# A change to a kernel

A Trainium2 kernel in Tile for eight cores. Each change is traced through the code before it is run; then its result is given, and at the end why.

## The inputs

From the reference program:

~~~python
kernel_name = 'mk_flamingo_gated_d1_seqx_r4_0554d2'
~~~

The reference program's inputs, by name, type and shape, before any split over the cores:

~~~text
x: bfloat16 [8, 256, 256]
ctx_768: bfloat16 [8, 120, 192]
g_xattn: bfloat16 [1]
g_ffn: bfloat16 [1]
L0_xattn_Wq: bfloat16 [256, 512]
L0_xattn_Wk: bfloat16 [192, 512]
L0_xattn_Wv: bfloat16 [192, 512]
L0_xattn_Wout: bfloat16 [512, 256]
L0_xattn_bout: bfloat16 [256]
L0_ffn_gate_w: bfloat16 [256, 8]
L0_ffn_w_gate: bfloat16 [8, 256, 512]
L0_ffn_w_up: bfloat16 [8, 256, 512]
L0_ffn_w_down: bfloat16 [8, 512, 256]
L0_ffn_ws_gate: bfloat16 [256, 512]
L0_ffn_ws_up: bfloat16 [256, 512]
L0_ffn_ws_down: bfloat16 [512, 256]
~~~

## The kernel

This version passes the check below.

~~~python
import concourse.bass as bass
from concourse import mybir
from concourse.libnrt import PhysicalAddress, get_dma_mask_from_physical, logical_to_physical_core_id
from concourse.masks import make_identity
F32 = mybir.dt.float32
BF16 = mybir.dt.bfloat16
ACT = mybir.ActivationFunctionType
ALU = mybir.AluOpType
AX = mybir.AxisListType
HEADS = 8
NCTX = 120
LN_EPS = 1e-5
TOPK_EPS = 1e-20
CAP = 128
def input_shard_spec():
    cores = ("core_a", "core_b", "hbm")
    return {"x": (cores, None, None), "ctx_768": (cores, None, None)}
def kernel(tc, ins, outs):
    nc = tc.nc
    out = outs[0]
    x = ins["x"]
    ctx = ins["ctx_768"]
    from contextlib import ExitStack
    with ExitStack() as es:
        cp = es.enter_context(tc.sbuf_pool(name="const", bufs=1))
        wp = es.enter_context(tc.sbuf_pool(name="work", bufs=1))
        hp = es.enter_context(tc.sbuf_pool(name="hid", bufs=3))
        pp = es.enter_context(tc.psum_pool(name="ps", bufs=6))
        yp = es.enter_context(tc.psum_pool(name="yps", bufs=1))
        def bank(dt=F32):
            n = 512 if dt == F32 else 1024
            return pp.tile([128, n], dt, name="bank", tag="bank")
        xs = cp.tile([128, 2, 256], BF16, name="xs")
        nc.sync.dma_start(out=xs[:], in_=x[0].rearrange("(p t) h -> p t h", t=2))
        cs = cp.tile([NCTX, 192], BF16, name="cs")
        nc.scalar.dma_start(out=cs[:], in_=ctx[0])
        wk = cp.tile([96, 2, 512], BF16, name="wk")
        nc.sync.dma_start(out=wk[:], in_=ins["L0_xattn_Wk"].rearrange("(p c) n -> p c n", c=2))
        wq = cp.tile([128, 2, 512], BF16, name="wq")
        nc.scalar.dma_start(out=wq[:], in_=ins["L0_xattn_Wq"].rearrange("(p c) n -> p c n", c=2))
        nc.scalar.preload_act_table_set("natural_log_exp_and_others")
        gx = cp.tile([128, 2], BF16, name="gx")
        nc.sync.dma_start(out=gx[:, 0:1], in_=ins["g_xattn"][:].partition_broadcast(128))
        nc.sync.dma_start(out=gx[:, 1:2], in_=ins["g_ffn"][:].partition_broadcast(128))
        wv = cp.tile([96, 2, 512], BF16, name="wv")
        nc.sync.dma_start(out=wv[:], in_=ins["L0_xattn_Wv"].rearrange("(p c) n -> p c n", c=2))
        bo = cp.tile([1, 256], BF16, name="bo")
        nc.sync.dma_start(out=bo[:], in_=ins["L0_xattn_bout"][:].unsqueeze(0))
        wo = cp.tile([128, 4, 256], BF16, name="wo")
        nc.sync.dma_start(out=wo[:], in_=ins["L0_xattn_Wout"].rearrange("(k p) n -> p k n", p=128))
        gw = cp.tile([128, 2, 8], BF16, name="gw")
        nc.sync.dma_start(out=gw[:], in_=ins["L0_ffn_gate_w"].rearrange("(p c) e -> p c e", c=2))
        WG, WU, WD = [], [], []
        srcs = [("L0_ffn_ws_gate", "L0_ffn_ws_up", "L0_ffn_ws_down", None)] + [
            ("L0_ffn_w_gate", "L0_ffn_w_up", "L0_ffn_w_down", e) for e in range(8)
        ]
        for i, (g, u, d, e) in enumerate(srcs):
            sel = (lambda n: ins[n] if e is None else ins[n][e])
            tg = cp.tile([128, 2, 512], BF16, name=f"wg{i}")
            nc.sync.dma_start(out=tg[:], in_=sel(g).rearrange("(p c) n -> p c n", c=2))
            tu = cp.tile([128, 2, 512], BF16, name=f"wu{i}")
            nc.sync.dma_start(out=tu[:], in_=sel(u).rearrange("(p c) n -> p c n", c=2))
            td = cp.tile([128, 4, 256], BF16, name=f"wd{i}")
            nc.sync.dma_start(out=td[:], in_=sel(d).rearrange("(p c) n -> p c n", c=4))
            WG.append(tg), WU.append(tu), WD.append(td)
        order = es.enter_context(ExitStack())
        order.enter_context(
            tc.manual_schedule(
                engines={mybir.EngineType.PE, mybir.EngineType.Activation, mybir.EngineType.DVE, mybir.EngineType.Pool}
            )
        )
        ident = cp.tile([128, 128], BF16, name="ident")
        make_identity(nc, ident[:])
        ones = cp.tile([128, 128], BF16, name="ones")
        nc.vector.memset(ones[:], 1.0)
        eps = cp.tile([128, 1], F32, name="eps")
        nc.vector.memset(eps[:], LN_EPS)
        kbd = cp.tile([128, 4, 2, NCTX], BF16, name="kbd")
        nc.vector.memset(kbd[:], 0.0)
        vx = cp.tile([NCTX, 8, 65], BF16, name="vx")
        nc.vector.memset(vx[:, :, 64:65], 1.0)
        upper = cp.tile([128, 128], BF16, name="upper")
        nc.gpsimd.memset(upper[:], 1.0)
        nc.gpsimd.affine_select(
            out=upper[:], in_=upper[:], compare_op=ALU.is_gt, fill=0.0, base=0, pattern=[[1, 128]], channel_multiplier=-1
        )
        ioti = cp.tile([128, 256], mybir.dt.int32, name="ioti")
        nc.gpsimd.iota(ioti[:], pattern=[[1, 256]], base=1, channel_multiplier=0)
        iot = cp.tile([128, 256], BF16, name="iot")
        nc.gpsimd.tensor_copy(iot[:], ioti[:])
        euler = cp.tile([128, 16], F32, name="euler")
        nc.gpsimd.memset(euler[:], 2.718281828459045)
        every = cp.tile([128, 7, 2, 256], BF16, name="every")
        nc.gpsimd.memset(every[:], 0.0)
        po = [yp.tile([128, 512], F32, name=f"po{t}", tag=f"yb{t}") for t in range(2)]
        def warm(n):
            for _ in range(n):
                nc.tensor.matmul(po[1][:, 256:384], ones[:], ones[:], start=True, stop=True, skip_group_check=True)
        warm(24)
        pc = bank(BF16)
        pcv = pc[:96, 0:240].rearrange("p (c n) -> p c n", c=2)
        for c in range(2):
            nc.tensor.transpose(pcv[:, c, :], cs[:, c::2], ident[:NCTX, :NCTX])
        st1 = wp.tile([128, 2, 6], F32, name="st1")
        mv1 = wp.tile([128, 2, 2], F32, name="mv1")
        rs1 = wp.tile([128, 2], F32, name="rs1")
        for t in range(2):
            nc.vector.bn_stats(out=st1[:, t, :], in_=xs[:, t, :])
        for t in range(2):
            nc.vector.bn_aggr(out=mv1[:, t, :], in_=st1[:, t, :])
        cT = cp.tile([96, 2, NCTX], BF16, name="cT")
        nc.vector.tensor_copy(cT[:], pcv)
        nc.scalar.activation(rs1[:], mv1[:, :, 1], ACT.Ln, bias=eps[:])
        nc.scalar.activation(rs1[:], rs1[:], ACT.Exp, scale=-0.5)
        xn = wp.tile([128, 2, 256], BF16, name="xn")
        for t in range(2):
            nc.vector.tensor_scalar(
                xn[:, t, :], xs[:, t, :], mv1[:, t, 0:1], rs1[:, t : t + 1], ALU.subtract, ALU.mult
            )
        warm(5)
        pks = [bank(), bank()]
        for m in range(4):
            pkv = pks[m // 2][:, 0:240].rearrange("p (m n) -> p m n", m=2)
            for c in range(2):
                nc.tensor.matmul(pkv[:, m % 2, :], wk[:, c, m * 128 : (m + 1) * 128], cT[:, c, :], start=(c == 0), stop=(c == 1))
        def kcopy(m2, eng):
            pkv = pks[m2][:, 0:240].rearrange("p (m n) -> p m n", m=2)
            eng(kbd[0:64, 2 * m2 : 2 * m2 + 2, 0, :], pkv[0:64])
            eng(kbd[64:128, 2 * m2 : 2 * m2 + 2, 1, :], pkv[64:128])
        kcopy(0, nc.scalar.copy)
        warm(2)
        xT = wp.tile([128, 2, 256], BF16, name="xT")
        pxs = [bank(BF16), bank(BF16)]
        for t in range(2):
            for c in range(2):
                nc.tensor.transpose(pxs[c][:, t * 128 : (t + 1) * 128], xn[:, t, c::2], ident[:])
        nc.vector.tensor_copy(xT[:, 0, :], pxs[0][:, 0:256])
        nc.scalar.copy(xT[:, 1, :], pxs[1][:, 0:256])
        kcopy(1, nc.vector.tensor_copy)
        qT = wp.tile([128, 4, 256], BF16, name="qT")
        pqs = [bank(), bank()]
        for k in range(4):
            for c in range(2):
                nc.tensor.matmul(
                    pqs[k // 2][:, (k % 2) * 256 : (k % 2 + 1) * 256], wq[:, c, k * 128 : (k + 1) * 128], xT[:, c, :],
                    start=(c == 0), stop=(c == 1),
                )
        for g in range(2):
            nc.scalar.mul(qT[:, 2 * g : 2 * g + 2, :], pqs[g][:].rearrange("p (m n) -> p m n", m=2), 0.125)
        tgc = wp.tile([128, 2], F32, name="tgc")
        tg2 = cp.tile([128, 2], F32, name="tg2")
        tgb = wp.tile([1, 256], BF16, name="tgb")
        nc.vector.tensor_scalar(tgc[:], gx[:], 30.0, -30.0, ALU.min, ALU.max)
        nc.scalar.activation(tgc[:], tgc[:], ACT.Exp, scale=2.0)
        nc.vector.tensor_scalar(tgc[:], tgc[:], 1.0, None, ALU.add)
        nc.vector.reciprocal(tgc[:], tgc[:])
        nc.vector.tensor_scalar(tg2[:], tgc[:], -2.0, 1.0, ALU.mult, ALU.add)
        negm = wp.tile([128, 2, 8], BF16, name="negm")
        eT = wp.tile([NCTX, 2, 8, 128], BF16, name="eT")
        att = wp.tile([128, 2, 512], BF16, name="att")
        rsum = wp.tile([128, 2, 8], F32, name="rsum")
        aT = wp.tile([128, 2, 4, 128], BF16, name="aT")
        pst, pav, pat = {}, {}, {}
        def maxes(t, g):
            psim = bank()
            for pr in range(2):
                k = g * 2 + pr
                nc.tensor.matmul(
                    psim[:, pr * 240 : (pr + 1) * 240], qT[:, k, t * 128 : (t + 1) * 128],
                    kbd[:, k].rearrange("p a n -> p (a n)"), start=True, stop=True,
                )
            nc.vector.tensor_reduce(
                out=negm[:, t, g * 4 : g * 4 + 4], in_=psim[:, 0:480].rearrange("p (h n) -> p h n", h=4),
                axis=AX.X, op=ALU.max, negate=True,
            )
        def sims(t, g):
            pst[t, g] = bank()
            for j in range(4):
                k, a = g * 2 + j // 2, j % 2
                nc.tensor.matmul(
                    pst[t, g][:NCTX, j * 128 : (j + 1) * 128], kbd[:, k, a, :], qT[:, k, t * 128 : (t + 1) * 128],
                    start=(j == 0), stop=False, skip_group_check=True,
                )
        def exps(t, g):
            for j in range(4):
                h = g * 4 + j
                nc.tensor.matmul(
                    pst[t, g][:NCTX, j * 128 : (j + 1) * 128], negm[:, t, h : h + 1].to_broadcast([128, NCTX]), ident[:],
                    start=False, stop=(j == 3), skip_group_check=True,
                )
            nc.scalar.activation(
                eT[:, t, g * 4 : g * 4 + 4, :], pst[t, g][:NCTX, :].rearrange("p (h n) -> p h n", h=4), ACT.Exp
            )
        def av(t, g):
            pav[t, g] = bank()
            for j in range(4):
                h = g * 4 + j
                nc.tensor.matmul(pav[t, g][:, j * 65 : (j + 1) * 65], eT[:, t, h, :], vx[:, h, :], start=True, stop=True)
        def norm(t, g):
            v = pav[t, g][:, 0:260].rearrange("p (h d) -> p h d", h=4)
            r = rsum[:, t, g * 4 : g * 4 + 4]
            nc.vector.reciprocal(r, v[:, :, 64])
            nc.vector.tensor_tensor(
                att[:, t, g * 256 : (g + 1) * 256].rearrange("p (h d) -> p h d", h=4),
                v[:, :, 0:64], r.unsqueeze(2).to_broadcast([128, 4, 64]), ALU.mult,
            )
        def att_t(t, g):
            pat[t, g] = bank(BF16)
            for k in range(2):
                kk = 2 * g + k
                nc.tensor.transpose(pat[t, g][:, k * 128 : (k + 1) * 128], att[:, t, kk * 128 : (kk + 1) * 128], ident[:])
        def att_copy(t, g, eng):
            eng(aT[:, t, 2 * g : 2 * g + 2, :], pat[t, g][:, 0:256].rearrange("p (k n) -> p k n", k=2))
        def wout(t, g):
            for k in range(2 * g, 2 * g + 2):
                nc.tensor.matmul(
                    po[t][:, 0:256], aT[:, t, k, :], wo[:, k, :], start=False, stop=(k == 3), skip_group_check=True
                )
        maxes(0, 0)
        maxes(0, 1)
        pv = bank()
        for c in range(2):
            nc.tensor.matmul(pv[:NCTX, :], cT[:, c, :], wv[:, c, :], start=(c == 0), stop=(c == 1))
        sims(0, 0)
        nc.scalar.activation(
            vx[:, :, 0:64], pv[:NCTX, :].rearrange("p (h d) -> p h d", h=8), ACT.Copy, scale=tg2[:NCTX, 0:1]
        )
        sims(0, 1)
        maxes(1, 0)
        exps(0, 0)
        maxes(1, 1)
        exps(0, 1)
        sims(1, 0)
        sims(1, 1)
        pgs = bank()
        for c in range(2):
            nc.tensor.matmul(pgs[:, 0:8], ones[:], gw[:, c, :], start=(c == 0), stop=(c == 1))
        for t in range(2):
            nc.tensor.matmul(po[t][:, 0:256], ident[:], xs[:, t, :], start=True, stop=False, skip_group_check=True)
        av(0, 0)
        exps(1, 0)
        av(0, 1)
        exps(1, 1)
        norm(0, 0)
        norm(0, 1)
        att_t(0, 0)
        att_copy(0, 0, nc.scalar.copy)
        av(1, 0)
        att_t(0, 1)
        att_copy(0, 1, nc.scalar.copy)
        av(1, 1)
        norm(1, 0)
        norm(1, 1)
        nc.vector.tensor_scalar(tgb[:], bo[:], tg2[0:1, 0:1], None, ALU.mult)
        wout(0, 0)
        att_t(1, 0)
        att_copy(1, 0, nc.scalar.copy)
        wout(0, 1)
        nc.tensor.matmul(po[0][:, 0:256], ones[0:1, :], tgb[:], start=False, stop=True, skip_group_check=True)
        att_t(1, 1)
        att_copy(1, 1, nc.scalar.copy)
        nc.tensor.matmul(po[1][:, 0:256], ones[0:1, :], tgb[:], start=False, stop=False, skip_group_check=True)
        wout(1, 0)
        wout(1, 1)
        h1 = wp.tile([128, 2, 256], BF16, name="h1")
        l1 = wp.tile([128, 2, 256], BF16, name="l1")
        x2 = wp.tile([128, 2, 256], BF16, name="x2")
        st2 = wp.tile([128, 2, 6], F32, name="st2")
        mv2 = wp.tile([128, 2, 2], F32, name="mv2")
        rs2 = wp.tile([128, 2], F32, name="rs2")
        hrs = wp.tile([128, 2], F32, name="hrs")
        nmr = wp.tile([128, 1], F32, name="nmr")
        gws = wp.tile([128, 2, 8], F32, name="gws")
        gwc = wp.tile([128, 2, 2, 8], BF16, name="gwc")
        def stats2(t):
            nc.vector.bn_stats(out=st2[:, t, :], in_=po[t][:, 0:256])
            nc.vector.bn_aggr(out=mv2[:, t, :], in_=st2[:, t, :])
        def rstd2(t):
            nc.scalar.activation(rs2[:, t : t + 1], mv2[:, t, 1:2], ACT.Ln, bias=eps[:])
            nc.scalar.activation(rs2[:, t : t + 1], rs2[:, t : t + 1], ACT.Exp, scale=-0.5)
        def high(t):
            nc.scalar.copy(h1[:, t, :], po[t][:, 0:256])
        def low(t):
            nc.vector.tensor_tensor(l1[:, t, :], po[t][:, 0:256], h1[:, t, :], ALU.subtract)
        def transposed(src, t, dst, eng):
            ps = bank(BF16)
            for c in range(2):
                nc.tensor.transpose(ps[:, c * 128 : (c + 1) * 128], src[:, t, c::2], ident[:])
            eng(dst[:, :, t * 128 : (t + 1) * 128], ps[:, 0:256].rearrange("p (c n) -> p c n", c=2))
        h1T = wp.tile([128, 2, 256], BF16, name="h1T")
        l1T = wp.tile([128, 2, 256], BF16, name="l1T")
        x2T = wp.tile([128, 2, 256], BF16, name="x2T")
        for c in range(2):
            nc.vector.scalar_tensor_tensor(gws[:, c, :], pgs[:, 0:8], -1.0 / 256.0, gw[:, c, :], ALU.mult, ALU.add)
        nc.vector.tensor_copy(gwc[:, 0], gws[:])
        stats2(0)
        high(0)
        rstd2(0)
        nc.vector.tensor_tensor(gwc[:, 1], gws[:], gwc[:, 0], ALU.subtract)
        low(0)
        nc.vector.tensor_scalar(x2[:, 0, :], po[0][:, 0:256], mv2[:, 0, 0:1], rs2[:, 0:1], ALU.subtract, ALU.mult)
        stats2(1)
        high(1)
        rstd2(1)
        transposed(x2, 0, x2T, nc.scalar.copy)
        transposed(h1, 0, h1T, nc.scalar.copy)
        low(1)
        nc.vector.tensor_scalar(x2[:, 1, :], po[1][:, 0:256], mv2[:, 1, 0:1], rs2[:, 1:2], ALU.subtract, ALU.mult)
        nc.gpsimd.tensor_scalar(hrs[:], rs2[:], 0.5, None, ALU.mult)
        y = bank()[:].rearrange("p (t n) -> p t n", t=2)
        nc.tensor.matmul(y[:, 0, :], ident[:], h1[:, 0, :], start=True, stop=False, skip_group_check=True)
        nc.tensor.matmul(y[:, 0, :], ident[:], l1[:, 0, :], start=False, stop=False, skip_group_check=True)
        transposed(h1, 1, h1T, nc.scalar.copy)
        transposed(l1, 0, l1T, nc.vector.tensor_copy)
        transposed(l1, 1, l1T, nc.vector.tensor_copy)
        for src in (h1, l1):
            nc.tensor.matmul(y[:, 1, :], ident[:], src[:, 1, :], start=False, stop=False, skip_group_check=True)
        transposed(x2, 1, x2T, nc.vector.tensor_copy)
        junk = wp.tile([128, 1], F32, name="junk")
        nc.scalar.activation(junk[:], h1T[:, 0, 255:256], ACT.Silu)
        pr_ = bank()
        prv = pr_[:, 0:16].rearrange("p (t e) -> p t e", t=2)
        ppos = bank()
        gbank, ubank = [bank(), bank()], [bank(), bank()]
        sp = yp.tile([128, 512], F32, name="sp", tag="yb0")
        yop = yp.tile([128, 512], F32, name="yop", tag="yb1")
        sgs, hids = {}, {}
        def activate(key, b):
            sgs[key] = hp.tile([128, 512], BF16, name="sg", tag="sg")
            nc.scalar.activation(sgs[key][:], gbank[b][:], ACT.Silu)
        def product(key, b):
            hids[key] = hp.tile([128, 512], BF16, name="hd", tag="hd")
            nc.vector.tensor_tensor(hids[key][:], ubank[b][:], sgs[key][:], ALU.mult)
        def shared_product(key, b, half):
            if half == 0:
                hids[key] = hp.tile([128, 512], BF16, name="hd", tag="hd")
            o = slice(half * 256, (half + 1) * 256)
            nc.vector.scalar_tensor_tensor(
                hids[key][:, o], ubank[b][:, o], tg2[:, 1:2], sgs[key][:, o], ALU.mult, ALU.mult
            )
        def shared_mm(half, ps, w):
            for j in range(2):
                for c in range(2):
                    nc.tensor.matmul(
                        ps[:, j * 256 : (j + 1) * 256], w[:, c, half * 2 + j :: 4], x2T[:, c, :], start=(c == 0), stop=(c == 1)
                    )
        for t in range(2):
            terms = [(h1T, 0), (h1T, 1), (l1T, 0)]
            for i, (src, part) in enumerate(terms):
                for c in range(2):
                    nc.tensor.matmul(
                        prv[:, t, :], src[:, c, t * 128 : (t + 1) * 128], gwc[:, part, c, :],
                        start=(i == 0 and c == 0), stop=(i == 2 and c == 1),
                    )
        shared_mm(0, gbank[0], WG[0])
        activate("s0", 0)
        shared_mm(0, ubank[0], WU[0])
        mx = wp.tile([128, 2, 8], F32, name="mx")
        mr = wp.tile([128, 2, 8], F32, name="mr")
        for t in range(2):
            nc.vector.max(out=mx[:, t, :], in_=prv[:, t, :])
        nc.vector.memset(mx[:, :, 2:8], 3.0e38)
        for t in range(2):
            nc.vector.match_replace(out=mr[:, t, :], in_to_replace=mx[:, t, :], in_values=prv[:, t, :], imm_value=-3.0e38)
        mask = wp.tile([128, 2, 8], BF16, name="mask")
        nc.vector.tensor_tensor(mask[:], mr[:], prv, ALU.not_equal)
        dl = wp.tile([128, 2, 8], F32, name="dl")
        nc.vector.tensor_tensor(dl[:], prv, mx[:, :, 0:1].to_broadcast([128, 2, 8]), ALU.subtract)
        pposv = ppos[:, 0:16].rearrange("p (t e) -> p t e", t=2)
        nc.tensor.matmul(pposv[:, 0, :], upper[:], mask[:, 0, :], start=True, stop=True)
        nc.tensor.matmul(pposv[:, 1, :], ones[:], mask[:, 0, :], start=True, stop=False)
        nc.tensor.matmul(pposv[:, 1, :], upper[:], mask[:, 1, :], start=False, stop=True)
        for t in range(2):
            nc.tensor.matmul(ppos[0:1, 32:40], ones[:, 0:1], mask[:, t, :], start=(t == 0), stop=(t == 1))
        slot = wp.tile([128, 2, 8], F32, name="slot")
        nc.vector.scalar_tensor_tensor(slot[:], pposv, 1.0, mask[:], ALU.add, ALU.mult)
        cnt = wp.tile([1, 8], mybir.dt.int32, name="cnt")
        nc.vector.tensor_scalar(cnt[:], ppos[0:1, 32:40], float(CAP), 1.0, ALU.min, ALU.max)
        tot = wp.tile([1, 9], mybir.dt.int32, name="tot")
        G = cp.tile([128, 8, 2, CAP], BF16, name="G")
        def onehot(e):
            for t in range(2):
                nc.vector.tensor_scalar(G[:, e, t, :], iot[:, 0:CAP], slot[:, t, e : e + 1], None, ALU.is_equal)
        onehot(0)
        shared_mm(1, gbank[1], WG[0])
        activate("s1", 1)
        shared_mm(1, ubank[1], WU[0])
        for half in range(2):
            shared_product("s0", 0, half)
        onehot(1)
        for half in range(2):
            shared_product("s1", 1, half)
        nc.vector.tensor_copy(tot[:, 0:8], ppos[0:1, 32:40])
        nc.vector.tensor_reduce(out=tot[:, 8:9], in_=ppos[0:1, 32:40], axis=AX.X, op=ALU.max)
        th = wp.tile([128, 2, 8], F32, name="th")
        for t in range(2):
            nc.scalar.activation(th[:, t, :], dl[:, t, :], ACT.Tanh, scale=hrs[:, t : t + 1])
        pd = wp.tile([128, 2, 8], F32, name="pd")
        pe_ = wp.tile([128, 2, 8], F32, name="pe")
        nc.gpsimd.tensor_scalar(pd[:], th[:], -1.0, 1.0, ALU.mult, ALU.add)
        nc.vector.reciprocal(pd[:], pd[:])
        nc.vector.scalar_tensor_tensor(pe_[:], th[:], 1.0, pd[:], ALU.add, ALU.mult)
        pm = wp.tile([128, 2, 8], F32, name="pm")
        nc.gpsimd.tensor_tensor(pm[:], pe_[:], mask[:], ALU.mult)
        onehot(2)
        ss = wp.tile([128, 2, 2], F32, name="ss")
        nc.vector.tensor_reduce(out=ss[:, 0, :], in_=pe_[:], axis=AX.X, op=ALU.add)
        nc.vector.tensor_reduce(out=ss[:, 1, :], in_=pm[:], axis=AX.X, op=ALU.add)
        den = wp.tile([128, 2], F32, name="den")
        nc.vector.scalar_tensor_tensor(den[:], ss[:, 0, :], TOPK_EPS, ss[:, 1, :], ALU.mult, ALU.add)
        rd = wp.tile([128, 2], F32, name="rd")
        nc.vector.reciprocal(rd[:], den[:])
        wt = wp.tile([128, 2, 8], F32, name="wt")
        nc.vector.scalar_tensor_tensor(
            wt[:], pm[:], tg2[:, 1:2], rd[:].unsqueeze(2).to_broadcast([128, 2, 8]), ALU.mult, ALU.mult
        )
        D = cp.tile([128, 8, 2, 128], BF16, name="D")
        for e in range(8):
            for t in range(2):
                nc.gpsimd.tensor_scalar(D[:, e, t, :], ident[:], wt[:, t, e : e + 1], None, ALU.mult)
        xgp = bank()
        xgs, ssb, yos = {}, {}, {}
        def shared_down(half):
            hd = hids[f"s{half}"]
            for j in range(2):
                m = half * 2 + j
                for t in range(2):
                    nc.tensor.matmul(
                        y[:, t, :], hd[:, j * 256 + t * 128 : j * 256 + (t + 1) * 128], WD[0][:, m, :],
                        start=False, stop=False, skip_group_check=True,
                    )
        def load_widths():
            _, ns = nc.values_load_multi_w_load_instructions(
                cnt[0:1, 0:8], engines=[mybir.EngineType.PE], min_val=1, max_val=CAP,
                skip_runtime_bounds_check_because="cnt is clamped to 1 .. CAP when it is written",
            )
            regs = [nc.tensor.shape_register(e) for e in range(8)]
            for e in range(0, 8, 4):
                nc.tensor.move_shape(regs[e : e + 4], [[(1, n)] for n in ns[e : e + 4]])
            return regs
        def gather(e, dynamic=True):
            for c in range(2):
                for t in range(2):
                    o, r = xgp[:, c * CAP : (c + 1) * CAP], G[:, e, t, :]
                    if dynamic:
                        o, r = o.shape_from_register(widths[e]), r.shape_from_register(widths[e])
                    nc.tensor.matmul(o, x2[:, t, c::2], r, start=(t == 0), stop=(t == 1), skip_group_check=True)
            xgs[e] = hp.tile([128, 2, CAP], BF16, name="xg", tag="xg")
            nc.scalar.copy(xgs[e][:], xgp[:, 0 : 2 * CAP].rearrange("p (c n) -> p c n", c=2))
        def gate_up(e):
            b = e % 2
            for ps, w in ((gbank[b], WG[e + 1]), (ubank[b], WU[e + 1])):
                for m in range(4):
                    for c in range(2):
                        nc.tensor.matmul(
                            ps[:, m * CAP : (m + 1) * CAP].shape_from_register(widths[e]), w[:, c, m::4],
                            xgs[e][:, c, :].shape_from_register(widths[e]),
                            start=(c == 0), stop=(c == 1), skip_group_check=True,
                        )
            activate(e, b)
        def scatter_weights(e):
            for t in range(2):
                nc.tensor.matmul(sp[:CAP, t * 128 : (t + 1) * 128], G[:, e, t, :], D[:, e, t, :], start=True, stop=True)
            ssb[e] = hp.tile([128, 2, 128], BF16, name="ssb", tag="ssb")
            nc.vector.tensor_copy(ssb[e][:CAP], sp[:CAP, 0:256].rearrange("p (t n) -> p t n", t=2))
        def down(e):
            for m in range(4):
                nc.tensor.matmul(
                    yop[:CAP, 0:256], hids[e][:, m * CAP : (m + 1) * CAP], WD[e + 1][:, m, :], start=(m == 0), stop=(m == 3)
                )
            yos[e] = hp.tile([128, 256], BF16, name="yo", tag="yo")
            nc.scalar.copy(yos[e][:CAP], yop[:CAP, 0:256])
        def scatter(e, last=False):
            for t in range(2):
                nc.tensor.matmul(
                    y[:, t, :], ssb[e][:CAP, t, :], yos[e][:CAP, :], start=False, stop=last, skip_group_check=True
                )
        nc.tensor.matmul(xgp[:, 0 : 2 * CAP], ident[:], x2T[:, 0, 0 : 2 * CAP], start=True, stop=True, skip_group_check=True)
        gather(0, dynamic=False)
        widths = load_widths()
        shared_down(0)
        for i in range(8):
            gate_up(i)
            if i + 1 < 8:
                gather(i + 1)
            if i == 0:
                shared_down(1)
            if i + 3 < 8:
                onehot(i + 3)
            if i >= 2:
                scatter_weights(i - 2)
            if i >= 1:
                down(i - 1)
            if i >= 3:
                scatter(i - 3)
            product(i, i % 2)
        scatter_weights(6)
        scatter(5)
        scatter_weights(7)
        down(7)
        scatter(6)
        scatter(7, last=True)
        trio = [mybir.EngineType.PE, mybir.EngineType.Activation, mybir.EngineType.DVE]
        bounded = "counts of 256 tokens"
        most = nc.values_load(tot[0:1, 8:9], engines=trio, min_val=0, max_val=256, skip_runtime_bounds_check_because=bounded)
        order.close()
        def rest(e):
            g2 = hp.tile([128, 2, 128], BF16, name="g2", tag="g2")
            for t in range(2):
                nc.vector.tensor_scalar(g2[:, t, :], iot[:, CAP : CAP + 128], slot[:, t, e : e + 1], None, ALU.is_equal)
            for c in range(2):
                for t in range(2):
                    nc.tensor.matmul(xgp[:, c * 128 : (c + 1) * 128], x2[:, t, c::2], g2[:, t, :], start=(t == 0), stop=(t == 1))
            xg = hp.tile([128, 2, 128], BF16, name="xg2", tag="xg2")
            nc.scalar.copy(xg[:], xgp[:, 0:256].rearrange("p (c n) -> p c n", c=2))
            for ps, w in ((gbank[0], WG[e + 1]), (ubank[0], WU[e + 1])):
                for m in range(4):
                    for c in range(2):
                        nc.tensor.matmul(
                            ps[:, m * 128 : (m + 1) * 128], w[:, c, m::4], xg[:, c, :], start=(c == 0), stop=(c == 1)
                        )
            sg = hp.tile([128, 512], BF16, name="sg", tag="sg")
            nc.scalar.activation(sg[:], gbank[0][:], ACT.Silu)
            hd = hp.tile([128, 512], BF16, name="hd", tag="hd")
            nc.vector.tensor_tensor(hd[:], ubank[0][:], sg[:], ALU.mult)
            for t in range(2):
                nc.tensor.matmul(sp[:, t * 128 : (t + 1) * 128], g2[:, t, :], D[:, e, t, :], start=True, stop=True)
            sb = hp.tile([128, 2, 128], BF16, name="ssb", tag="ssb")
            nc.vector.tensor_copy(sb[:], sp[:, 0:256].rearrange("p (t n) -> p t n", t=2))
            for m in range(4):
                nc.tensor.matmul(
                    yop[:, 0:256], hd[:, m * 128 : (m + 1) * 128], WD[e + 1][:, m, :], start=(m == 0), stop=(m == 3)
                )
            yo = hp.tile([128, 256], BF16, name="yo", tag="yo")
            nc.scalar.copy(yo[:], yop[:, 0:256])
            for t in range(2):
                nc.tensor.matmul(y[:, t, :], sb[:, t, :], yo[:], start=False, stop=True, skip_group_check=True)
        with tc.If(most > CAP, preferred_fallthrough_block=False):
            for e in range(8):
                n = nc.values_load(
                    tot[0:1, e : e + 1], engines=trio, min_val=0, max_val=256, skip_runtime_bounds_check_because=bounded
                )
                with tc.If(n > CAP):
                    rest(e)
        ob = wp.tile([128, 2, 256], BF16, name="ob")
        with tc.collective(replica_groups=[list(range(8))], shared_outs=[every[:]], sems=2) as cc:
            for t in range(2):
                (nc.vector.tensor_copy if t else nc.scalar.copy)(ob[:, t, :], y[:, t, :])
            for arm in tc.SwitchCoreId([mybir.EngineType.Pool], n=128):
                rank = arm.logical % 8
                base = arm.logical - rank
                root = logical_to_physical_core_id(base, arm.node_id_4)
                if rank:
                    dst = PhysicalAddress.from_phys(root, node_id=arm.node_id_4)
                    for t in range(2):
                        cc.remote_dma(
                            every[:, rank - 1, t, :], ob[:, t, :], remote_sem=cc.sems[t],
                            pid=dst.pnc, routing_id=dst.rid,
                            dma_engine_mask=get_dma_mask_from_physical(arm.pa.phys, root),
                        )
                else:
                    inc = 0
                    for r in range(1, 8):
                        src = logical_to_physical_core_id(base + r, arm.node_id_4)
                        inc += bin(get_dma_mask_from_physical(src, root)).count("1")
                    cc.wait_entry_barrier(synchronizes=[every[:]])
                    for t in range(2):
                        cc.wait_inc(cc.sems[t], inc, acquire=[every[:, :, t, :]])
        ov = out.rearrange("r (p t) h -> p r t h", t=2)
        for t in range(2):
            nc.sync.dma_start(out=ov[:, 0, t, :], in_=ob[:, t, :])
            nc.scalar.dma_start(out=ov[:, 1:8, t, :], in_=every[:, :, t, :])
~~~

## The check

Each version is built for the chip and then run in the instruction-level simulator with its race detector on. The run must end, and the outputs must be finite and agree with the reference within bounds. A version can fail by a data race, a semaphore race, a deadlock, NaN or inf, wrong values, a read of memory that it has not written, or a refusal by the build. The simulator fills memory that was never written with NaN and refuses most reads of bytes that still belong to an earlier tile. Tile gives a tile its slot at its first write; tiles of one tag take their slots in the order in which the code first writes them, while other ready work may be reordered; a deadlock over slots is found when the kernel is built. The race detector takes semaphore waits and drains, with what follows from them, as order. Queue order serves between TensorE's matmuls and transposes, except in the row-tile case below; on another engine it does not order a compute instruction's write after an earlier compute instruction's read, whatever the distance. It also counts as data races, when nothing orders them, two engines on one PSUM bank and 32-partition quadrant, reads included; two matmuls from different row tiles of one tiling mode into one bank and quadrant; and two Pool instructions in which different Q7 cores both read or both write the same 16 partitions, the cores being counted from each operand's start partition. A wait on an engine's compute instruction covers its earlier compute instructions. Most reads of SBUF or PSUM bytes last written under another tensor's name are refused, padding included.

## Change 1, to the kernel above

~~~diff
--- before.py
+++ after.py
@@ -26,6 +26,7 @@
         wp = es.enter_context(tc.sbuf_pool(name="work", bufs=1))
         hp = es.enter_context(tc.sbuf_pool(name="hid", bufs=3))
         pp = es.enter_context(tc.psum_pool(name="ps", bufs=6))
+        rp = es.enter_context(tc.sbuf_pool(name="rest", bufs=1))
         yp = es.enter_context(tc.psum_pool(name="yps", bufs=1))
         def bank(dt=F32):
             n = 512 if dt == F32 else 1024
@@ -137,6 +138,9 @@
         nc.vector.tensor_copy(xT[:, 0, :], pxs[0][:, 0:256])
         nc.scalar.copy(xT[:, 1, :], pxs[1][:, 0:256])
         kcopy(1, nc.vector.tensor_copy)
+        tgc = wp.tile([128, 2], F32, name="tgc")
+        nc.vector.tensor_scalar(tgc[:], gx[:], 30.0, -30.0, ALU.min, ALU.max)
+        nc.scalar.activation(tgc[:], tgc[:], ACT.Exp, scale=2.0)
         qT = wp.tile([128, 4, 256], BF16, name="qT")
         pqs = [bank(), bank()]
         for k in range(4):
@@ -145,16 +149,13 @@
                     pqs[k // 2][:, (k % 2) * 256 : (k % 2 + 1) * 256], wq[:, c, k * 128 : (k + 1) * 128], xT[:, c, :],
                     start=(c == 0), stop=(c == 1),
                 )
-        for g in range(2):
-            nc.scalar.mul(qT[:, 2 * g : 2 * g + 2, :], pqs[g][:].rearrange("p (m n) -> p m n", m=2), 0.125)
-        tgc = wp.tile([128, 2], F32, name="tgc")
         tg2 = cp.tile([128, 2], F32, name="tg2")
         tgb = wp.tile([1, 256], BF16, name="tgb")
-        nc.vector.tensor_scalar(tgc[:], gx[:], 30.0, -30.0, ALU.min, ALU.max)
-        nc.scalar.activation(tgc[:], tgc[:], ACT.Exp, scale=2.0)
         nc.vector.tensor_scalar(tgc[:], tgc[:], 1.0, None, ALU.add)
         nc.vector.reciprocal(tgc[:], tgc[:])
         nc.vector.tensor_scalar(tg2[:], tgc[:], -2.0, 1.0, ALU.mult, ALU.add)
+        for g in range(2):
+            nc.scalar.mul(qT[:, 2 * g : 2 * g + 2, :], pqs[g][:].rearrange("p (m n) -> p m n", m=2), 0.125)
         negm = wp.tile([128, 2, 8], BF16, name="negm")
         eT = wp.tile([NCTX, 2, 8, 128], BF16, name="eT")
         att = wp.tile([128, 2, 512], BF16, name="att")
@@ -241,6 +242,13 @@
         exps(1, 0)
         av(0, 1)
         exps(1, 1)
+        gws = wp.tile([128, 2, 8], F32, name="gws")
+        gwc = wp.tile([128, 2, 2, 8], BF16, name="gwc")
+        nc.vector.tensor_scalar(tgb[:], bo[:], tg2[0:1, 0:1], None, ALU.mult)
+        for c in range(2):
+            nc.vector.scalar_tensor_tensor(gws[:, c, :], pgs[:, 0:8], -1.0 / 256.0, gw[:, c, :], ALU.mult, ALU.add)
+        nc.vector.tensor_copy(gwc[:, 0], gws[:])
+        nc.vector.tensor_tensor(gwc[:, 1], gws[:], gwc[:, 0], ALU.subtract)
         norm(0, 0)
         norm(0, 1)
         att_t(0, 0)
@@ -251,7 +259,6 @@
         av(1, 1)
         norm(1, 0)
         norm(1, 1)
-        nc.vector.tensor_scalar(tgb[:], bo[:], tg2[0:1, 0:1], None, ALU.mult)
         wout(0, 0)
         att_t(1, 0)
         att_copy(1, 0, nc.scalar.copy)
@@ -270,8 +277,6 @@
         rs2 = wp.tile([128, 2], F32, name="rs2")
         hrs = wp.tile([128, 2], F32, name="hrs")
         nmr = wp.tile([128, 1], F32, name="nmr")
-        gws = wp.tile([128, 2, 8], F32, name="gws")
-        gwc = wp.tile([128, 2, 2, 8], BF16, name="gwc")
         def stats2(t):
             nc.vector.bn_stats(out=st2[:, t, :], in_=po[t][:, 0:256])
             nc.vector.bn_aggr(out=mv2[:, t, :], in_=st2[:, t, :])
@@ -290,18 +295,14 @@
         h1T = wp.tile([128, 2, 256], BF16, name="h1T")
         l1T = wp.tile([128, 2, 256], BF16, name="l1T")
         x2T = wp.tile([128, 2, 256], BF16, name="x2T")
-        for c in range(2):
-            nc.vector.scalar_tensor_tensor(gws[:, c, :], pgs[:, 0:8], -1.0 / 256.0, gw[:, c, :], ALU.mult, ALU.add)
-        nc.vector.tensor_copy(gwc[:, 0], gws[:])
         stats2(0)
         high(0)
         rstd2(0)
-        nc.vector.tensor_tensor(gwc[:, 1], gws[:], gwc[:, 0], ALU.subtract)
-        low(0)
+        stats2(1)
         nc.vector.tensor_scalar(x2[:, 0, :], po[0][:, 0:256], mv2[:, 0, 0:1], rs2[:, 0:1], ALU.subtract, ALU.mult)
-        stats2(1)
         high(1)
         rstd2(1)
+        low(0)
         transposed(x2, 0, x2T, nc.scalar.copy)
         transposed(h1, 0, h1T, nc.scalar.copy)
         low(1)
@@ -475,6 +476,9 @@
                 nc.tensor.matmul(
                     y[:, t, :], ssb[e][:CAP, t, :], yos[e][:CAP, :], start=False, stop=last, skip_group_check=True
                 )
+        trio = [mybir.EngineType.PE, mybir.EngineType.Activation, mybir.EngineType.DVE]
+        bounded = "counts of 256 tokens"
+        most = nc.values_load(tot[0:1, 8:9], engines=trio, min_val=0, max_val=256, skip_runtime_bounds_check_because=bounded)
         nc.tensor.matmul(xgp[:, 0 : 2 * CAP], ident[:], x2T[:, 0, 0 : 2 * CAP], start=True, stop=True, skip_group_check=True)
         gather(0, dynamic=False)
         widths = load_widths()
@@ -493,25 +497,20 @@
                 down(i - 1)
             if i >= 3:
                 scatter(i - 3)
+            if i == 7:
+                scatter_weights(6)
+                scatter_weights(7)
             product(i, i % 2)
-        scatter_weights(6)
         scatter(5)
-        scatter_weights(7)
-        down(7)
         scatter(6)
-        scatter(7, last=True)
-        trio = [mybir.EngineType.PE, mybir.EngineType.Activation, mybir.EngineType.DVE]
-        bounded = "counts of 256 tokens"
-        most = nc.values_load(tot[0:1, 8:9], engines=trio, min_val=0, max_val=256, skip_runtime_bounds_check_because=bounded)
-        order.close()
         def rest(e):
-            g2 = hp.tile([128, 2, 128], BF16, name="g2", tag="g2")
+            g2 = rp.tile([128, 2, 128], BF16, name="g2", tag="g2")
             for t in range(2):
                 nc.vector.tensor_scalar(g2[:, t, :], iot[:, CAP : CAP + 128], slot[:, t, e : e + 1], None, ALU.is_equal)
             for c in range(2):
                 for t in range(2):
                     nc.tensor.matmul(xgp[:, c * 128 : (c + 1) * 128], x2[:, t, c::2], g2[:, t, :], start=(t == 0), stop=(t == 1))
-            xg = hp.tile([128, 2, 128], BF16, name="xg2", tag="xg2")
+            xg = rp.tile([128, 2, 128], BF16, name="xg2", tag="xg2")
             nc.scalar.copy(xg[:], xgp[:, 0:256].rearrange("p (c n) -> p c n", c=2))
             for ps, w in ((gbank[0], WG[e + 1]), (ubank[0], WU[e + 1])):
                 for m in range(4):
@@ -519,19 +518,19 @@
                         nc.tensor.matmul(
                             ps[:, m * 128 : (m + 1) * 128], w[:, c, m::4], xg[:, c, :], start=(c == 0), stop=(c == 1)
                         )
-            sg = hp.tile([128, 512], BF16, name="sg", tag="sg")
+            sg = rp.tile([128, 512], BF16, name="sg", tag="rsg")
             nc.scalar.activation(sg[:], gbank[0][:], ACT.Silu)
-            hd = hp.tile([128, 512], BF16, name="hd", tag="hd")
+            hd = rp.tile([128, 512], BF16, name="hd", tag="rhd")
             nc.vector.tensor_tensor(hd[:], ubank[0][:], sg[:], ALU.mult)
             for t in range(2):
                 nc.tensor.matmul(sp[:, t * 128 : (t + 1) * 128], g2[:, t, :], D[:, e, t, :], start=True, stop=True)
-            sb = hp.tile([128, 2, 128], BF16, name="ssb", tag="ssb")
+            sb = rp.tile([128, 2, 128], BF16, name="ssb", tag="rssb")
             nc.vector.tensor_copy(sb[:], sp[:, 0:256].rearrange("p (t n) -> p t n", t=2))
             for m in range(4):
                 nc.tensor.matmul(
                     yop[:, 0:256], hd[:, m * 128 : (m + 1) * 128], WD[e + 1][:, m, :], start=(m == 0), stop=(m == 3)
                 )
-            yo = hp.tile([128, 256], BF16, name="yo", tag="yo")
+            yo = rp.tile([128, 256], BF16, name="yo", tag="ryo")
             nc.scalar.copy(yo[:], yop[:, 0:256])
             for t in range(2):
                 nc.tensor.matmul(y[:, t, :], sb[:, t, :], yo[:], start=False, stop=True, skip_group_check=True)
@@ -542,6 +541,9 @@
                 )
                 with tc.If(n > CAP):
                     rest(e)
+        down(7)
+        scatter(7, last=True)
+        order.close()
         ob = wp.tile([128, 2, 256], BF16, name="ob")
         with tc.collective(replica_groups=[list(range(8))], shared_outs=[every[:]], sems=2) as cc:
             for t in range(2):
~~~

### Trace

1. The diff, hunk by hunk.
 - New SBUF pool `rp`, `bufs=1`.
 - `tgc` clamp and Exp move ahead of the q matmuls; the rest of the `tg2` chain moves ahead of the `qT` muls.
 - `gws`, `gwc` and `tgb` are computed after `exps(1, 1)`; their old places are deleted.
 - `stats2(1)` moves before the `x2[:, 0, :]` op, and `low(0)` after `rstd2(1)`.
 - `most` is loaded before the first `xgp` matmul.
 - `scatter_weights(6)` and `(7)` move into trip i=7, before `product`.
 - `down(7)`, `scatter(7)` and `order.close()` move after the `tc.If` block.
 - `rest` takes its tiles from `rp`, with tags g2, xg2, rsg, rhd, rssb, ryo.

2. Space. One copy of each `rp` tile costs 512 (g2) + 512 (xg2) + 1024 (sg) + 1024 (hd) + 512 (sb) + 512 (yo) = 4096 bytes per partition. `hp` loses tags g2 and xg2, 2 × 3 × 512 = 3072. Growth is 1024 bytes, which is small. PSUM stays at 6 + 2 = 8 banks.

3. The `tgc` hunk. Is anything read before it is written? `gx` comes from two DMAs at the top. The clamp writes `tgc` on VectorE, Exp rewrites it on ScalarE, then add, reciprocal and the `tg2` op follow in program order. The first reader of `tg2` is the `vx` activation, `scale=tg2[:NCTX, 0:1]`, much later. `qT` is first read in `maxes(0, 0)`, after the muls. The muls still read `pqs` after their matmuls. Each cross-engine edge runs forward in program order, so per-engine program order cannot form a cycle here.

4. The router-weight hunk. `pgs` is written by `nc.tensor.matmul(pgs[:, 0:8], ones[:], gw[:, c, :], ...)` before `av(0, 0)`, so the moved `scalar_tensor_tensor` reads written columns. It has one PSUM input and one SBUF input, and the PSUM page of the Trainium skill allows one PSUM tensor input per VectorE instruction. `gws` is fully written by c=0,1 before `gwc[:, 0]`, and that before `gwc[:, 1]`. `tgb` reads `bo` and `tg2`, both earlier, and its first reader is the K=1 matmul into `po[0]`, later. Both `gws` and `gwc` are declared just before their first write.

5. Could the moved `pgs` reads upset the six "bank" slots? No tile of tag "bank" changes its place in the first-write order: `pgs`, `pav[0,0]`, `pav[0,1]`, `pat` and so on follow as before. `pgs` now loses its last reader earlier, so its slot frees earlier. A later tile waiting on that slot waits on less than before. Moving VectorE work ahead of `norm(0, 0)` delays it only; the moved work needs neither att nor any later bank.

6. The second normalisation. `stats2(1)` reads `po[1]`, whose last matmul is in `wout(1, 1)`, earlier. `x2[:, 0, :]` reads `mv2[:, 0]` and `rs2[:, 0:1]`, from `stats2(0)` and `rstd2(0)`, both still ahead. `low(0)` reads `h1[:, 0]` from `high(0)`. Readers of `l1[:, 0]`, namely the y matmul and `transposed(l1, 0, ...)`, come later. Does VectorE now meet ScalarE on one bank, such as `high(1)` with `stats2(1)` on `po[1]`? They are accesses to one tile by two engines, and the bank tracker serialises same-bank pairs. `sp` and `yop` take the slots of `po[0]` and `po[1]`; all po readers still precede their first writes.

7. `most`. It reads `tot[0:1, 8:9]`, written by the VectorE `tensor_reduce` before `th`, so the bytes exist under that name. Nothing rewrites `tot`. The value now stays in a register on three engines through the expert loop, beside the width registers on TensorE: one more live value. The printed lines give no register limit, so no fault follows.

8. Loop trips. For i=0: gate_up(0), gather(1), shared_down(1), onehot(3), product(0), unchanged. For i=3: scatter_weights(1), down(2), scatter(0), unchanged. For i=7: gate_up(7), scatter_weights(5), down(6), scatter(4), then scatter_weights(6) and (7), product(7).
 Are three "ssb" slots enough? `ssb[5]` takes the slot of `ssb[2]`, read by scatter(2) at i=5. `ssb[6]` takes that of `ssb[3]`, read by scatter(3) at i=6. `ssb[7]` takes that of `ssb[4]`, whose reader scatter(4) stands just before at i=7. The live tiles are then 5, 6, 7, exactly three, and no release lies ahead of its taker.
 `sp` is refilled for 6 and 7 only after the VectorE copy of the previous contents. `G[:, 7]` was written at i=4 by onehot(7). `D` is complete earlier on Pool.

9. What crosses the `If`? `hids[7]` (tag hd), `ssb[7]` (tag ssb) and `y`. Would `rest` overwrite or wait on them? Its tiles are now in `rp` under other tags, so no hp slot is asked for while 7 is live. Had they stayed in hp, eight conditional bodies would have rotated through live slots; the pool closes that. Within `rp`, with `bufs=1`, the g2 of expert e+1 needs only the readers of expert e's g2, all earlier in the same body. The same holds for the other five tags.

10. PSUM inside `rest`: `gbank[0]` and `ubank[0]` were last read for expert 6 by activate(6) and product(6). Expert 7 uses b=1, and its product is before the `If`. `sp` was last copied for `ssb[7]`, also before the `If`. `yop` was last read for `yos[6]`; down(7) rewrites it afterwards with `start=(m == 0)`. `xgp` is not needed after gather(7) and its copy. So no pending value is clobbered.

11. `y` accumulation. `rest` adds with `start=False`, then `scatter(7, last=True)` adds with `start=False`. `stop=True` in the middle is harmless: the PSUM page of the Trainium skill says `last_mm` has no observable effect. No `start=True` touches the y bank after its first matmul, so bits stay set and the sums are the same, only reordered. `skip_group_check=True` stands on both.

12. `yos[7]` takes the "yo" slot of `yos[4]`, read by scatter(4) at i=7. scatter(5) and scatter(6) run before the `If` and use `yos[5]` and `yos[6]`, written by down(5) at i=6 and down(6) at i=7. `ob` reads y after scatter(7).

13. `tc.If` now stands inside `manual_schedule`. Its body uses TensorE, ScalarE and VectorE, the same `trio` that loads the condition. Whether the builder takes a conditional there is not shown by the printed lines; program order around it is consistent, which leaves only an unknown.

14. Weighing: no fault was found. The riskiest new access is down(7) reading `hids[7]` after `rest`; it is closed by `hd = rp.tile([128, 512], BF16, name="hd", tag="rhd")`. The residual doubt is the conditional within the manual schedule. The forecast is a pass.

Verdict before the run: it passes the check (chance of passing: 80 in 100).

### Result

The version passed the check.

## Why change 1 passed

A near version deadlocked:

~~~text
concourse.bass_interp.DeadlockException: Deadlock detected!
Tile hd_981 (needed by I-947, BassTileConditionalBlock from kernel.py::536) is waiting for a slot of tag 'hd' (without tag= or offset=, a tile's tag is its name) of pool 'hid' (bufs=3); only 1 of that tag's slots is held (by hd_941), but this control-flow block can't start until as many are free as its body uses.
If the tiles on a line above must be live at the same time, raise bufs= for their tag or give some of them another tag.
Core 0, ins I-1324, InstMatmult from kernel.py::468 deadlocked waiting for instruction I-1321, InstTensorCopy from kernel.py::533 to complete in instruction I-1324
[cut]
~~~

From that version to this one (the hunks that bear on the fault; 3 others are left out):

~~~diff
--- before.py
+++ after.py
@@ -27,4 +27,5 @@
         hp = es.enter_context(tc.sbuf_pool(name="hid", bufs=3))
         pp = es.enter_context(tc.psum_pool(name="ps", bufs=6))
+        rp = es.enter_context(tc.sbuf_pool(name="rest", bufs=1))
         yp = es.enter_context(tc.psum_pool(name="yps", bufs=1))
         def bank(dt=F32):
@@ -518,11 +519,11 @@
                             ps[:, m * 128 : (m + 1) * 128], w[:, c, m::4], xg[:, c, :], start=(c == 0), stop=(c == 1)
                         )
-            sg = hp.tile([128, 512], BF16, name="sg", tag="sg")
+            sg = rp.tile([128, 512], BF16, name="sg", tag="rsg")
             nc.scalar.activation(sg[:], gbank[0][:], ACT.Silu)
-            hd = hp.tile([128, 512], BF16, name="hd", tag="hd")
+            hd = rp.tile([128, 512], BF16, name="hd", tag="rhd")
             nc.vector.tensor_tensor(hd[:], ubank[0][:], sg[:], ALU.mult)
             for t in range(2):
                 nc.tensor.matmul(sp[:, t * 128 : (t + 1) * 128], g2[:, t, :], D[:, e, t, :], start=True, stop=True)
-            sb = hp.tile([128, 2, 128], BF16, name="ssb", tag="ssb")
+            sb = rp.tile([128, 2, 128], BF16, name="ssb", tag="rssb")
             nc.vector.tensor_copy(sb[:], sp[:, 0:256].rearrange("p (t n) -> p t n", t=2))
             for m in range(4):
~~~

The riskiest move puts `down(7)` and `scatter(7, last=True)` after the `tc.If` block. `hids[7]` and `ssb[7]` are written before the block and read after it, so each keeps a slot of its three-slot `hid` tag while the block runs.

The near version shows the danger. There `rest` took `sg`, `hd` and `ssb` from `hid` under the tags of the expert loop. Its message says tile hd_981, needed by the BassTileConditionalBlock, waits for a slot of tag 'hd', of which one is held, by hd_941 (likely `hids[7]`). The rule comes from the message: a control-flow block cannot start until as many slots are free as its body uses. `rest` is printed for eight experts, so likely it wants all three. `hids[7]` is freed only by `down(7)`, which stands after the block, so neither can go first. That deadlock is found at build, so no program exists.

`hd = rp.tile([128, 512], BF16, name="hd", tag="rhd")` keeps this version right: the body draws on `rp`, and nothing live across the block holds a slot there. `tag="rssb"` does the same for `ssb[7]`; an `ssb` deadlock alone is not run. In the earlier kernel `down(7)` and `scatter(7, last=True)` stood before the block, so both tiles could be released first.

On a chip. No chip run of this version is shown, and a pass in the simulator leaves that open.

The trace in hindsight. Step 9 decided it: `hids[7]` and `ssb[7]` cross the `If`, and `rp` separates them from the body's tiles.

Its counterfactual is false: "eight conditional bodies would have rotated through live slots". The message shows that the block does not start at all while hd_941 holds one of the three slots.

The recounts hold: step 2 gives 4096 − 3072 = 1024 bytes and 8 banks, and the slot pairs of steps 8 and 12 agree with the code.

Step 13 left to an unseen builder whether a conditional may stand inside the manual schedule, and step 7 left the register limit open. The pass settles both for this build.

To carry over. When work is moved past a conditional block, list the tiles live across it and check that the body asks for no slot of their pool tags that only code after the block can free.
